# Block of two attentions, paged key cache and a LoRA feed-forward layer

A Trainium2 kernel in Tile, and a series of changes to it. Each change is traced through the code, then its result is given.

A first loop over `k in range(2 * B + 1)` computes a causal attention for 8 sequences and leaves its result transposed in the `x1T` tiles, except for the last sequence, whose tile `flip_last` fills at `u == 0` of the second loop. A second loop over `u in range(N + 1)` walks 64 units, each one key/value group of one sequence with 4 query heads, and attends over 4 gathered cache blocks plus the 128 new tokens. For units 4 and up, the Vector engine transposes keys and queries in 32x32 blocks into `flk` and `flq`; `keys_out` writes those to DRAM and `keys_in` reads them back into `kT` and `qT` with the dimension on the partitions. Matmuls fill rotating PSUM slots that the Scalar and Vector engines empty, and the sums collected in `y_acc` go through a feed-forward layer with merged adapters. Semaphores are generated from recorded tile accesses, and the SBUF and PSUM tiles of one tag share its `bufs` slots.

## The inputs

The reference program's inputs, by name, type and shape:

~~~text
x: float32 [8, 128, 512]
itok_B_3_7: int32 [8]
itok_Bx16_0_63: int32 [8, 16]
itok_B_207_1644: int32 [8]
L0_cond_weight: float32 [8, 512, 512]
L0_attn_wq: float32 [512, 512]
L0_attn_wk: float32 [512, 128]
L0_attn_wv: float32 [512, 128]
L0_attn_wo: float32 [512, 512]
L0_cond2_Wq: float32 [4096, 512]
L0_cond2_Wk: float32 [1024, 512]
L0_cond2_Wv: float32 [1024, 512]
L0_cond2_Wo: float32 [512, 4096]
L0_cond2_q_norm_w: float32 [128]
L0_cond2_k_norm_w: float32 [128]
L0_cond2_k_cache: float32 [64, 32, 8, 128]
L0_cond2_v_cache: float32 [64, 32, 8, 128]
L0_ffn_gate: float32 [8, 16]
L0_ffn_kernel: float32 [512, 512]
L0_ffn_bias: float32 [512]
L0_ffn_lora_A: float32 [16, 32, 512]
L0_ffn_lora_B: float32 [16, 512, 32]
L0_ffn_lora_A_shared: float32 [32, 512]
L0_ffn_lora_B_shared: float32 [512, 32]
~~~

## The kernel

This version passes the check below. Parts that the changes do not touch are left out, as marked.

~~~python
import math
from contextlib import ExitStack
import numpy as np
import concourse.bass as bass
import concourse.tile as tile
from concourse import mybir
from concourse._compat import with_exitstack
from concourse.masks import make_identity
F32 = mybir.dt.float32
BF16 = mybir.dt.bfloat16
I32 = mybir.dt.int32
AF = mybir.ActivationFunctionType
ALU = mybir.AluOpType
AX = mybir.AxisListType
PSUM = bass.MemoryType.PSUM
P = 128
B, S, DM = 8, 128, 512
KC = DM // P
NKV, REP = 8, 4
HD1 = 16
D2 = 128
NBLK = 4
PSIZE = 32
NLORA, RANK = 16, 32
NEG = -1.0e30
SCALE1 = HD1 ** -0.5
SCALE2 = D2 ** -0.5
EPS = 1e-6
PI = math.pi
# ... lines 30 to 32 left out
PI_IN = 3.1415925
ROUND = 12582912.0
@with_exitstack
def block_kernel(
# ... lines 37 to 46 left out
    wo1: bass.AP,
    wq2: bass.AP,
    wkv2: bass.AP,
    wo2: bass.AP,
    qn_w: bass.AP,
# ... lines 52 to 63 left out
):
    nc = tc.nc
    HALF = D2 // 2
    NK = NBLK * P + S
    lo, hi = slice(0, HALF), slice(HALF, D2)
    const = ctx.enter_context(tc.tile_pool(name="const", bufs=1))
    wpool = ctx.enter_context(tc.tile_pool(name="weights", bufs=2))
    both = ctx.enter_context(tc.tile_pool(name="both", bufs=2))
    p_tp = ctx.enter_context(tc.tile_pool(name="p_tp", bufs=2, space=PSUM))
    p_mm = ctx.enter_context(tc.tile_pool(name="p_mm", bufs=2, space=PSUM))
    p_sc = ctx.enter_context(tc.tile_pool(name="p_sc", bufs=2, space=PSUM))
    dram = ctx.enter_context(tc.tile_pool(name="dram", bufs=1, space=bass.MemoryType.DRAM))
    ctx.enter_context(tc.manual_schedule())
    def one(shape, dtype, name):
        return const.tile(shape, dtype, tag=name, name=name)
    def tile_a(shape, name):
        return both.tile(shape, F32, tag="a", name=name, bufs=9)
    ids = one([P, B], I32, "ids")
    nc.sync.dma_start(out=ids[:], in_=adapter.unsqueeze(0).to_broadcast([P, B]))
    iota_p = one([P, KC], I32, "iota_p")
    nc.gpsimd.iota(iota_p[:], pattern=[[P, KC]], base=0, channel_multiplier=1)
    iota_pf = one([P, KC], F32, "iota_pf")
    nc.vector.tensor_copy(iota_pf[:], iota_p[:])
    ident = one([P, P], F32, "ident")
    make_identity(nc, ident[:])
    idx_w = one([P, KC, B], I32, "idx_w")
    x1T = [one([P, KC, S], F32, f"x1T_{b}") for b in range(B)]
    lens_f = one([P, B], F32, "lens_f")
    minus_half = one([P, REP + 1], F32, "minus_half")
    tab_kept = dram.tile([B, P, 4, D2], F32, tag="tab", name="tab_kept")
    tabs = {}
    bias = one([P, DM], F32, "bias")
    w_eff = one([P, KC, DM], F32, "w_eff")
    a_eff = one([P, KC, B, RANK], F32, "a_eff")
    x1_kept = [dram.tile([P, DM], F32, tag=f"x1_{b}", name=f"x1_kept_{b}") for b in range(B)]
    b_kept = dram.tile([B, RANK, DM], F32, tag="b_eff", name="b_kept")
    res = {}
    oT_kept = one([P, REP, S], F32, "oT_kept")
    def load_tab(n):
        if n < N // 2:
            tabs[n] = both.tile([P, 4, D2], F32, tag="tab", name=f"tab_{n}")
            nc.sync.dma_start(out=tabs[n][:], in_=tab_kept[n % B])
    weights = {}
    def load_qkv(g):
        wq = wpool.tile([P, KC, REP * D2], F32, tag="wq", name=f"wq_{g}")
        wkv = wpool.tile([P, KC, 2 * D2], F32, tag="wkv", name=f"wkv_{g}")
        e = slice(g * REP * D2, (g + 1) * REP * D2)
        nc.sync.dma_start(out=wq[:], in_=wq2[:, e].rearrange("(c p) e -> p c e", p=P))
        nc.sync.dma_start(out=wkv[:], in_=wkv2[:, g, :].rearrange("(c p) e -> p c e", p=P))
        weights[g] = [wq, wkv]
    def load_wo(g):
        wo = wpool.tile([P, REP, DM], F32, tag="wo", name=f"wo_{g}")
        e = slice(g * REP * D2, (g + 1) * REP * D2)
        nc.sync.dma_start(out=wo[:], in_=wo2[e, :].rearrange("(r p) o -> p r o", p=P))
        weights[g].append(wo)
    units = [(2 * gp + n, b) for gp in range(NKV // 2) for b in range(B) for n in range(2)]
    N = len(units)
    st = [{} for _ in range(N)]
    masks = {}
    pairs = [{} for _ in range(N // 2)]
    def gather(n, key):
        if n >= N // 2:
            return
        gp, b = divmod(n, B)
        src, depth = {"kg": (k_cache, 2), "vg": (v_cache, 4)}[key]
        halves = pairs[n][key] = []
        for h in range(NBLK // 2):
            dst = both.tile([P, 2, 2, D2], F32, tag=key, name=f"{key}_{n}_{h}", bufs=depth)
            for c in range(2):
                at = b * NBLK + 2 * h + c
                nc.gpsimd.indirect_dma_start(
                    out=dst[:, c].rearrange("p n d -> p (n d)"),
                    out_offset=None,
                    in_=src,
                    in_offset=bass.IndirectOffsetOnAxis(ap=idx_kv[:, gp, at : at + 1], axis=0),
                )
            halves.append(dst)
    def cached(u, key, c):
        return pairs[u // 2][key][c // 2][:, c % 2, u % 2, :]
    def q_matmul(u, c):
        g, b = units[u]
        s = st[u]
        if c == 0:
            s["qp"] = p_mm.tile([P, REP, D2], F32, tag="mm", name=f"qp_{u}")
        nc.tensor.matmul(
            s["qp"][:].rearrange("p h d -> p (h d)"),
            x1T[b][:, c, :],
            weights[g][0][:, c, :],
            start=(c == 0),
            stop=(c == KC - 1),
        )
    def q_turn(u):
# ... lines 156 to 158 left out
        def table(t, cols):
            return tab[:, t, cols].unsqueeze(1).to_broadcast([P, REP, cols.stop - cols.start])
        s["ss"] = both.tile([P, REP + 1], F32, tag="ss", name=f"ss_{u}")
# ... lines 162 to 164 left out
        def turn():
            nc.vector.tensor_tensor(qa[:], qp[:], table(0, slice(0, D2)), ALU.mult)
            nc.vector.tensor_tensor(qb[:, :, lo], qp[:, :, hi], table(1, lo), ALU.mult)
            nc.vector.tensor_tensor(qb[:, :, hi], qp[:, :, lo], table(1, hi), ALU.mult)
            nc.gpsimd.tensor_tensor(qa[:], qa[:], qb[:], ALU.add)
            nc.scalar.activation(sq[:], qp[:], AF.Square)
        def squares():
            nc.vector.tensor_reduce(s["ss"][:, :REP], sq[:], AX.X, ALU.add)
        return turn, squares
    def kv_matmul(u, c):
        g, b = units[u]
        s = st[u]
        if c == 0:
            pool, tag = (p_tp, "tp") if u else (p_mm, "mm")
            s["kp"] = pool.tile([P, 2 * D2], F32, tag=tag, name=f"kvp_{u}")
        nc.tensor.matmul(
            s["kp"][:], x1T[b][:, c, :], weights[g][1][:, c, :], start=(c == 0), stop=(c == KC - 1)
        )
    def kv_turn(u):
        s = st[u]
        kp, ss, tab = s["kp"], s["ss"], tabs[u // 2]
        junk = both.tile([P, D2], F32, tag="junk", name=f"junk_{u}", bufs=1)
        nc.scalar.activation(junk[:], kp[:, :D2], AF.Square, accum_out=ss[:, REP:])
        vo = both.tile([P, D2], F32, tag="vo", name=f"vo_{u}", bufs=7)
        nc.scalar.copy(vo[:], kp[:, D2:])
        ka = both.tile([P, D2], F32, tag="ka", name=f"ka_{u}", bufs=3)
        kb = both.tile([P, D2], F32, tag="kb", name=f"kb_{u}")
        nc.vector.tensor_tensor(ka[:], kp[:, :D2], tab[:, 2, :], ALU.mult)
        nc.vector.tensor_tensor(kb[:, lo], kp[:, hi], tab[:, 3, lo], ALU.mult)
        nc.vector.tensor_tensor(kb[:, hi], kp[:, lo], tab[:, 3, hi], ALU.mult)
        nc.gpsimd.tensor_tensor(ka[:], ka[:], kb[:], ALU.add)
        s |= {"ka": ka, "vo": vo}
    def norms(u):
        s = st[u]
        ss, ka = s["ss"], s["ka"]
        nc.vector.tensor_scalar(ss[:], ss[:], 1.0 / D2, EPS, ALU.mult, ALU.add)
        rs = both.tile([P, REP + 1], F32, tag="rs", name=f"rs_{u}")
        nc.gpsimd.tensor_tensor(rs[:], ss[:], minus_half[:], ALU.pow)
        nq = both.tile([P, REP], F32, tag="nq", name=f"nq_{u}", bufs=6)
        nc.vector.tensor_scalar(nq[:], rs[:, :REP], -SCALE2, None, ALU.mult)
        nc.vector.tensor_scalar(ka[:], ka[:], rs[:, REP:], None, ALU.mult)
        s["nq"] = nq
    def queries(u):
        s = st[u]
        tp = p_tp.tile([P, REP, S], F32, tag="tp", name=f"qTp_{u}")
        for r in range(REP):
            nc.tensor.transpose(tp[:, r, :], s["qa"][:, r, :], ident[:])
        qT = tile_a([P, REP, S], f"qT_{u}")
        nc.scalar.copy(qT[:], tp[:])
        s["qT"] = [qT[:, r, :] for r in range(REP)]
    def keys(u):
        s = st[u]
        tp = p_tp.tile([P, NBLK, P], F32, tag="tp", name=f"kgTp_{u}")
        for c in range(NBLK):
            nc.tensor.transpose(tp[:, c, :], cached(u, "kg", c), ident[:])
        kT = tile_a([P, NBLK * 4, 32], f"kT_{u}")
        nc.scalar.copy(kT[:].rearrange("p k j -> p (k j)"), tp[:].rearrange("p c k -> p (c k)"))
        s["kT"] = kT[:].rearrange("p (c a) j -> p c a j", a=4)
    def own_keys(u):
        s = st[u]
        tp = p_tp.tile([P, S], F32, tag="tp", name=f"kTp_{u}")
        nc.tensor.transpose(tp[:], s["ka"][:], ident[:])
        kTo = both.tile([P, S], F32, tag="kTo", name=f"kTo_{u}")
        nc.scalar.copy(kTo[:], tp[:])
        s["kTo"] = kTo[:].rearrange("p (a j) -> p a j", j=32)
    with (
        tc.tile_pool(name="p1w", bufs=1) as p1w,
        tc.tile_pool(name="p1", bufs=2) as p1,
    ):
        wq_sb = p1w.tile([P, KC, REP * P], F32, tag="wq_sb", name="wq_sb")
        wk_sb = p1w.tile([P, KC, P], F32, tag="wk_sb", name="wk_sb")
        wv_sb = p1w.tile([P, KC, P], F32, tag="wv_sb", name="wv_sb")
        wo_sb = wpool.tile([P, REP, DM], F32, tag="wo", name="wo_sb")
        xss, cws = {}, {}
        def load_x(b):
            if b < B:
                xss[b] = p1.tile([P, DM], F32, tag="xs", name=f"xs_{b}", bufs=4)
                queue = nc.gpsimd if b in (2, 3) else nc.sync
                queue.dma_start(out=xss[b][:], in_=x[b])
        def gather_w(b):
            if b < B:
                cws[b] = [tile_a([P, DM], f"cw_{b}_{c}") for c in range(KC)]
                for c in range(KC):
                    nc.gpsimd.indirect_dma_start(
                        out=cws[b][c][:],
                        out_offset=None,
                        in_=cond_w,
                        in_offset=bass.IndirectOffsetOnAxis(ap=idx_w[:, c, b : b + 1], axis=0),
                    )
        load_x(0)
        lens = p1w.tile([P, B], I32, tag="lens", name="lens")
        nc.sync.dma_start(out=lens[:], in_=seqlens.unsqueeze(0).to_broadcast([P, B]))
        freq = both.tile([P, D2 // 2], F32, tag="junk", name="freq", bufs=1)
        nc.sync.dma_start(out=freq[:], in_=inv_freq.unsqueeze(0).to_broadcast([P, D2 // 2]))
        iota_s = one([P, 1], I32, "iota_s")
        for n in range(4):
            nc.gpsimd.iota(
                iota_s[n * PSIZE : (n + 1) * PSIZE, :],
                pattern=[[0, 1]],
# ... lines 264 to 266 left out
        odd = p1w.tile([P, 2], F32, tag="odd", name="odd")
# ... lines 268 to 270 left out
        vpad = [
            p1w.tile([P, 4, 2, 2, HD1], F32, tag=f"vpad_{n}", name=f"vpad_{n}") for n in range(2)
# ... lines 273 to 279 left out
        eye_f = p1w.tile([P, 32], F32, tag="eye_f", name="eye_f")
# ... lines 281 to 283 left out
        eye32 = p1w.tile([P, 4, 32], BF16, tag="eye32", name="eye32")
        nc.vector.tensor_copy(eye32[:], eye_f[:].unsqueeze(1).to_broadcast([P, 4, 32]))
        row = p1w.tile([P, 1], I32, tag="row", name="row")
        for n in range(4):
            nc.gpsimd.iota(
                row[32 * n : 32 * n + 32, :], pattern=[[0, 1]], base=0, channel_multiplier=1
            )
        row_f = p1w.tile([P, 1], F32, tag="row_f", name="row_f")
        nc.vector.tensor_copy(row_f[:], row[:])
        ahead = both.tile([P, 4, P], I32, tag="a", name="ahead", bufs=9)
        nc.gpsimd.iota(ahead[:], pattern=[[-32, 4], [1, P]], base=0, channel_multiplier=0)
        ahead_f = tile_a([P, 4, P], "ahead_f")
        nc.vector.tensor_copy(ahead_f[:], ahead[:])
        causal = p1w.tile([P, 4, P], BF16, tag="causal", name="causal")
        nc.vector.tensor_scalar(causal[:], ahead_f[:], row_f[:], NEG, ALU.is_lt, ALU.mult)
        gather_w(0)
        nc.gpsimd.dma_start(out=wq_sb[:], in_=wq1.rearrange("(c p) e -> p c e", p=P))
        gather_w(1)
        nc.gpsimd.dma_start(out=wo_sb[:], in_=wo1.rearrange("(r p) e -> p r e", p=P))
        load_x(2)
        load_x(3)
        for sb, src in ((wk_sb, wk1), (wv_sb, wv1)):
            nc.sync.dma_start(out=sb[:], in_=src.rearrange("(c p) e -> p c e", p=P))
        pages = p1w.tile([P, B * NBLK], I32, tag="pages", name="pages")
        for n in range(4):
            nc.sync.dma_start(
                out=pages[n * PSIZE : (n + 1) * PSIZE, :],
                in_=table[n : n + 1].rearrange("n b k -> n (b k)").to_broadcast([PSIZE, B * NBLK]),
            )
        load_x(1)
        wn = [both.tile([P, D2], F32, tag="kb", name=f"wn_{n}") for n in range(2)]
        nc.sync.dma_start(out=wn[0][:], in_=qn_w.unsqueeze(0).to_broadcast([P, D2]))
        nc.sync.dma_start(out=wn[1][:], in_=kn_w.unsqueeze(0).to_broadcast([P, D2]))
        idx_kv = one([P, NKV // 2, B * NBLK], I32, "idx_kv")
        def indices():
            iota_sf = one([P, 1], F32, "iota_sf")
            nc.vector.tensor_copy(iota_sf[:], iota_s[:])
            nc.vector.tensor_scalar(
                idx_kv[:, 0, :], pages[:], float(PSIZE * NKV // 2), iota_sf[:], ALU.mult, ALU.add
            )
            for g in range(1, NKV // 2):
                nc.vector.tensor_scalar(
                    idx_kv[:, g, :], idx_kv[:, 0, :], float(g), None, ALU.add
                )
        trig = {}
        def angles():
            fr = p1.tile([P, B, D2 // 2], F32, tag="pT", name="ang_f", bufs=5)
            kf = p1.tile([P, B, D2 // 2], F32, tag="pT", name="ang_k", bufs=5)
            for n, key in enumerate(("sin", "cos")):
                trig[key] = x1T[B - 1 - n][:].rearrange("p c (h d) -> p (c h) d", d=HALF)
            pos = p1.tile([P, B], F32, tag="pos", name="pos", bufs=1)
# ... lines 335 to 339 left out
            nc.vector.tensor_scalar(kf[:], kf[:], ROUND, None, ALU.subtract)
            for part in (TWO_PI_1, TWO_PI_2, TWO_PI_3):
                nc.vector.scalar_tensor_tensor(fr[:], kf[:], -part, fr[:], ALU.mult, ALU.add)
            nc.vector.tensor_scalar(kf[:], fr[:], PI / 2, -2 * PI, ALU.is_gt, ALU.mult)
            nc.vector.scalar_tensor_tensor(kf[:], fr[:], PI / 2, kf[:], ALU.add, ALU.add)
# ... lines 345 to 347 left out
        tab_all = p1w.tile([P, B, 4, D2], F32, tag="tab_all", name="tab_all")
        def tables(n):
            ca, sa = tab_all[:, :, 2 * n, :], tab_all[:, :, 2 * n + 1, :]
            for here, there in ((lo, hi), (hi, lo)):
                w_here = wn[n][:, here].unsqueeze(1).to_broadcast([P, B, HALF])
                w_there = wn[n][:, there].unsqueeze(1).to_broadcast([P, B, HALF])
                nc.gpsimd.tensor_tensor(ca[:, :, here], trig["cos"], w_here, ALU.mult)
                nc.gpsimd.tensor_tensor(sa[:, :, here], trig["sin"], w_there, ALU.mult)
            nc.gpsimd.tensor_scalar(sa[:, :, lo], sa[:, :, lo], -1.0, None, ALU.mult)
        merge = {}
        def merge_loads():
# ... lines 359 to 365 left out
            for key, src in (("las", lora_as), ("lbs", lora_bs)):
                merge[key] = p1.tile([RANK, DM], F32, tag=key, name=key, bufs=1)
                nc.sync.dma_start(out=merge[key][:], in_=src)
            merge["gc"] = p1.tile([P, 4, B], F32, tag="gc", name="gc", bufs=1)
# ... lines 370 to 374 left out
        def merge_gates():
            sel = p1.tile([P, RANK], F32, tag="sel", name="sel", bufs=1)
# ... lines 377 to 379 left out
            gs = [
                p1.tile([P, 2, B * RANK], F32, tag=f"gs_{n}", name=f"gs_{n}", bufs=1) for n in range(2)
# ... lines 382 to 390 left out
        def merge_a(i):
            ps = p_mm.tile([P, 512], F32, tag="mm", name=f"aeff_{i}")
            for c in range(4):
                nc.tensor.matmul(
                    ps[:, : B * RANK],
                    merge["la"][c][:, i * P : (i + 1) * P],
                    merge["gs"][c],
                    start=(c == 0),
                    stop=(c == 3),
                )
            nc.vector.tensor_copy(a_eff[:, i].rearrange("p b r -> p (b r)"), ps[:, : B * RANK])
        def merge_b(h):
            ps = p_mm.tile([P, 512], F32, tag="mm", name=f"beff_{h}")
# ... lines 404 to 416 left out
        def merge_w(i):
            ps = p_mm.tile([P, 512], F32, tag="mm", name=f"weff_{i}")
            nc.tensor.matmul(
                ps[:],
                merge["las"][:, i * P : (i + 1) * P],
                merge["lbs"][:],
                start=True,
                stop=True,
            )
            nc.vector.tensor_tensor(w_eff[:, i, :], ps[:], w_eff[:, i, :], ALU.add)
        xT, hT, qT, kbd = {}, {}, {}, {}
        def transposed(src, name):
            tp = p_tp.tile([P, 4, P], F32, tag="tp", name=name)
            for c in range(4):
                nc.tensor.transpose(tp[:, c, :], src[:, c * P : (c + 1) * P], ident[:])
            return tp
        def flip_x(b):
            tp = transposed(xss[b], f"xTp_{b}")
            xT[b] = both.tile([P, KC, S], F32, tag="kg", name=f"xT_{b}", bufs=2)
            nc.scalar.copy(xT[b][:], tp[:])
        def condition(b):
            hp = p_mm.tile([P, KC, S], F32, tag="mm", name=f"hp_{b}")
# ... lines 439 to 449 left out
            hT[b] = both.tile([P, KC, S], F32, tag="vg", name=f"hT_{b}", bufs=4)
            (nc.vector.tensor_copy if b else nc.scalar.copy)(hT[b][:], hp[:])
        def new_q(b):
            return p_mm.tile([P, REP, S], F32, tag="mm", name=f"qp1_{b}")
        def project_q(b, ps, heads):
            for r in heads:
                for c in range(KC):
                    nc.tensor.matmul(
                        ps[:, r, :],
                        wq_sb[:, c, r * P : (r + 1) * P],
                        hT[b][:, c, :],
                        start=(c == 0),
                        stop=(c == KC - 1),
                    )
        def keep_q(b, ps):
            qT[b] = p1.tile([P, REP, S], F32, tag="qT1", name=f"qT1_{b}")
            nc.vector.tensor_scalar(qT[b][:], ps[:], SCALE1, None, ALU.mult)
        def project_k(b):
            ps = p_mm.tile([P, 2, P], F32, tag="mm", name=f"kvp1_{b}")
            for c in range(KC):
                nc.tensor.matmul(
                    ps[:, 0, :], wk_sb[:, c, :], hT[b][:, c, :], start=(c == 0), stop=(c == KC - 1)
                )
            return ps
        def project_v(b, ps):
            for c in range(KC):
                nc.tensor.matmul(
                    ps[:, 1, :], hT[b][:, c, :], wv_sb[:, c, :], start=(c == 0), stop=(c == KC - 1)
                )
        def keep_k(b, ps):
            kbd[b] = p1.tile([P, 2, S], F32, tag="kbd", name=f"kbd_{b}")
            for half in range(2):
                nc.scalar.activation(
                    kbd[b][:, half, :], ps[:, 0, :], AF.Copy, scale=odd[:, half : half + 1]
                )
        def keep_v(b, ps):
            for half in range(2):
                nc.scalar.copy(
                    vpad[b % 2][:, :, half, half, :],
                    ps[:, 1, :].rearrange("p (j h d) -> p j h d", h=2, d=HD1)[:, :, half, :],
                )
        H = [{} for _ in range(2 * B)]
        def scores1(k):
            b, hb = divmod(k, 2)
            h = H[k]
            h["sc"] = [
                p_sc.tile([P, 2, 4 * S], F32, tag="sc", name=f"sc1_{k}_{n}") for n in range(2)
            ]
            for c in range(4):
                for j in range(4):
                    rows = slice(32 * j, 32 * j + 32)
                    nc.tensor.matmul(
                        h["sc"][j // 2][:, j % 2, :].rearrange("p (n t) -> p n t", n=4)[
# ... lines 503 to 509 left out
            for rr in range(2):
                for j in range(4):
                    rows = slice(32 * j, 32 * j + 32)
                    nc.tensor.matmul(
                        h["sc"][j // 2][:, j % 2, rr * 2 * S : (rr + 1) * 2 * S],
                        qT[b][rows, 2 * hb + rr, :],
                        kbd[b][rows].rearrange("p h t -> p (h t)"),
                        start=False,
                        stop=(rr == 1),
                    )
            h["nm"] = p1.tile([P, 2, 8], F32, tag="nm1", name=f"nm1_{k}")
# ... lines 521 to 529 left out
        def exps1(k, n):
            h = H[k]
            pr = p1.tile([P, 8, S], F32, tag="pr1", name=f"pr1_{k}_{n}", bufs=4)
            sc = h["sc"][n][:].rearrange("p j (h t) -> p (j h) t", t=S)
            for m in range(8):
                nc.scalar.activation(
                    pr[:, m, :], sc[:, m, :], AF.Exp, bias=h["nm"][:, n, m : m + 1]
                )
            h["pr"].append(pr)
        def divide1(k, n):
            h = H[k]
            sums = p1.tile([P, 8], F32, tag="sums1", name=f"sums1_{k}_{n}", bufs=4)
            pr = h["pr"][n]
            nc.vector.tensor_reduce(sums[:], pr[:], AX.X, ALU.add)
            nc.vector.reciprocal(sums[:], sums[:])
            nc.gpsimd.tensor_tensor(
                pr[:], pr[:], sums[:].unsqueeze(2).to_broadcast([P, 8, S]), ALU.mult
            )
        def flip_p(k, j, copy):
            h = H[k]
            tp = p_tp.tile([P, 2, 2, S], F32, tag="tp", name=f"pT1p_{k}_{j}")
# ... lines 551 to 557 left out
            pT = p1.tile([P, 2, 2 * S], F32, tag="pT", name=f"pT1_{k}_{j}", bufs=5)
            copy(pT[:], tp[:].rearrange("p h r t -> p h (r t)"))
            h[f"pT_{j}"] = pT
        oT = {}
        def values1(k):
            b, hb = divmod(k, 2)
            h = H[k]
            if hb == 0:
                oT[b] = p1.tile([P, REP, S], F32, tag="oT1", name=f"oT1_{b}") if b + 1 < B else oT_kept
            ps = p_mm.tile([P, 2 * S], F32, tag="mm", name=f"o1_{k}")
# ... lines 568 to 580 left out
        def out_proj1(b):
            ps = p_mm.tile([P, DM], F32, tag="mm", name=f"att1_{b}")
            for r in range(REP):
                nc.tensor.matmul(
                    ps[:], oT[b][:, r, :], wo_sb[:, r, :], start=(r == 0), stop=(r == REP - 1)
                )
            x1[b] = p1.tile([P, DM], F32, tag="x1", name=f"x1_{b}")
            nc.vector.tensor_tensor(x1[b][:], ps[:], xss[b][:], ALU.add)
            nc.sync.dma_start(out=x1_kept[b][:], in_=x1[b][:])
        def flip_x1(b):
            tp = transposed(x1[b], f"x1Tp_{b}")
            nc.scalar.copy(x1T[b][:], tp[:])
        by_vector, by_scalar = nc.vector.tensor_copy, nc.scalar.copy
        flip_x(0)
        turns = angles()
# ... lines 596 to 607 left out
        for k in range(2 * B + 1):
# ... lines 609 to 612 left out
            if hb == 0:
# ... lines 614 to 624 left out
                if k == 2 * B:
                    queries(0)
                if k:
                    flip_p(last, 0, by_vector)
# ... lines 629 to 651 left out
                if k == 2 * B - 4:
                    merge_gates()
            else:
                if b >= 1:
                    out_proj1(b - 1)
# ... lines 657 to 662 left out
                if more:
                    ps = new_q(b + 1)
                    project_q(b + 1, ps, range(REP - 1))
                else:
                    for c in range(KC):
                        q_matmul(0, c)
                    for part in q_turn(0):
                        part()
                    for c in range(KC):
                        kv_matmul(0, c)
                flip_p(last, 2, by_scalar)
                flip_p(last, 3, by_vector)
                if more:
                    project_q(b + 1, ps, (REP - 1,))
                    keep_q(b + 1, ps)
                else:
                    kv_turn(0)
                    norms(0)
# ... lines 681 to 690 left out
                elif b == 2:
                    tables(1)
                    nc.sync.dma_start(
                        out=tab_kept[:].rearrange("b p t d -> p b (t d)"),
                        in_=tab_all[:].rearrange("p b t d -> p b (t d)"),
                    )
                    load_tab(0)
                    load_tab(1)
                    nc.gpsimd.memset(minus_half[:], -0.5)
                elif b == 3:
                    load_qkv(1)
# ... lines 702 to 704 left out
                if b == 4:
                    nc.sync.dma_start(out=bias[:], in_=ffn_b.unsqueeze(0).to_broadcast([P, DM]))
                    merge_loads()
        keys(0)
        own_keys(0)
        for i in range(2, KC):
            merge_w(i)
    p2c = ctx.enter_context(tc.tile_pool(name="p2c", bufs=1))
    p2 = ctx.enter_context(tc.tile_pool(name="p2", bufs=2))
    place = p2c.tile([P, NK], F32, tag="place", name="place")
    place_i = p2.tile([P, NBLK * P], I32, tag="pr", name="place_i", bufs=4)
    nc.gpsimd.iota(place_i[:], pattern=[[1, NBLK * P]], base=0, channel_multiplier=0)
    nc.vector.tensor_copy(place[:, : NBLK * P], place_i[:])
    nc.gpsimd.memset(place[:, NBLK * P :], -3.0e38)
    y_acc = [p2c.tile([P, DM], F32, tag=f"y_{b}", name=f"y_{b}") for b in range(B)]
    x_last = p2c.tile([P, DM], F32, tag="res", name="x_last")
    nc.sync.dma_start(out=x_last[:], in_=x[B - 1])
    def out_proj_last():
        ps = p_mm.tile([P, DM], F32, tag="mm", name="att1_last")
        for r in range(REP):
            nc.tensor.matmul(
                ps[:], oT_kept[:, r, :], wo_sb[:, r, :], start=(r == 0), stop=(r == REP - 1)
            )
        x1 = tile_a([P, DM], "x1_last")
        nc.vector.tensor_tensor(x1[:], ps[:], x_last[:], ALU.add)
        nc.sync.dma_start(out=x1_kept[B - 1][:], in_=x1[:])
        return x1
    def flip_last(x1):
        tp = p_tp.tile([P, KC, S], F32, tag="tp", name="x1Tp_last")
        for c in range(KC):
            nc.tensor.transpose(tp[:, c, :], x1[:, c * P : (c + 1) * P], ident[:])
        nc.scalar.copy(x1T[B - 1][:], tp[:])
    FLAT = ["p b m c i -> p b (m c i)", "p b i r m -> p b (i r m)"]
    def turn_keys(n):
        flk = p2.tile([P, 4, 2, NBLK + 1, 32], F32, tag="flk", name=f"flk_{n}", bufs=1)
        for h, half in enumerate(pairs[n]["kg"]):
            for m in range(2):
                nc.vector.transpose(
                    flk[:, :, m, 2 * h : 2 * h + 2, :].rearrange("p b c i -> p c b i"),
                    half[:, :, m, :],
                )
        kT = p2.tile([P, 4, 2, NBLK + 1, 32], F32, tag="kT2", name=f"kT2_{n}")
        pairs[n]["fl"] = [flk, p2.tile([P, 4, 32, REP, 2], F32, tag="flq", name=f"flq_{n}", bufs=1)]
        qT = p2.tile([P, 4, 32, REP, 2], F32, tag="qT2", name=f"qT2_{n}")
        pairs[n]["to"] = [kT, qT]
        for m in range(2):
            s = st[2 * n + m]
            s["kT"] = kT[:, :, m, :NBLK].rearrange("p a c i -> p c a i")
            s["qT"] = [
                qT[:, :, :, r].rearrange("p a i m -> p (a i) m")[:, :, m] for r in range(REP)
            ]
            s["kTo"] = kT[:, :, m, NBLK]
    def turn_ahead(v):
        (flk, flq), m = pairs[v // 2]["fl"], v % 2
        nc.vector.transpose(
            flq[:, :, :, :, m].rearrange("p b i r -> p r b i"),
            st[v]["qa"][:].rearrange("p r d -> p (r d)"),
        )
        nc.vector.transpose(flk[:, :, m, NBLK], st[v]["ka"][:])
    def keys_out(n):
        pairs[n]["dr"] = []
        for k, fl in enumerate(pairs[n]["fl"]):
            kept = dram.tile([P, 4, 320 - 64 * k], F32, tag=f"fl{k}", name=f"kept{k}_{n}", bufs=2)
            nc.sync.dma_start(out=kept[:], in_=fl[:].rearrange(FLAT[k]))
            pairs[n]["dr"].append(kept)
    def keys_in(n):
        for k, to in enumerate(pairs[n]["to"]):
            kept = pairs[n]["dr"][k][:].rearrange("(a j) b x -> j b a x", j=32)
            for b in range(4):
                nc.sync.dma_start(
                    out=to[32 * b : 32 * b + 32].rearrange(FLAT[k]),
                    in_=kept[:, b],
                )
    def pair_keys(u):
        if u == 2:
            turn_keys(2)
            turn_ahead(4)
        if 1 < u < N - 2:
            if u % 2 == 0:
                turn_ahead(u + 3)
                keys_out(u // 2 + 1)
            else:
                keys_in(u // 2 + 1)
    def scores(u, between, after):
        s = st[u]
        b = units[u][1]
        nm = p2.tile([P, REP], F32, tag="nm", name=f"nm_{u}")
        sums = p2.tile([P, REP], F32, tag="sums", name=f"sums_{u}")
        mask = p2.tile([P, NK], F32, tag="mask", name=f"mask_{u}", bufs=1)
        nc.vector.tensor_scalar(mask[:], place[:], lens_f[:, b : b + 1], NEG, ALU.is_ge, ALU.mult)
        s["flips"] = p2.tile([P, 4, NBLK + 1, REP, 32], F32, tag="flips", name=f"fl_{u}", bufs=1)
        prs = []
        def divide(r):
            nc.vector.reciprocal(sums[:, r : r + 1], sums[:, r : r + 1])
            nc.scalar.activation(prs[r][:], prs[r][:], AF.Copy, scale=sums[:, r : r + 1])
        def turn(r):
            nc.vector.transpose(
                s["flips"][:, :, :, r, :].rearrange("p b c j -> p c b j"), prs[r][:]
            )
        for r in range(REP):
            sc = p_sc.tile([P, 1024], F32, tag="sc", name=f"sc_{u}_{r}")
            nc.tensor.matmul(
                sc[:, : NBLK * P].rearrange("p (c a j) -> p c a j", c=NBLK, j=32),
                s["qT"][r],
                s["kT"],
                start=True,
                stop=True,
            )
            nc.tensor.matmul(
                sc[:, NBLK * P : NK].rearrange("p (a j) -> p a j", j=32),
                s["qT"][r],
                s["kTo"],
                start=True,
# ... lines 818 to 820 left out
            pr = p2.tile([P, NK], F32, tag="pr", name=f"pr_{u}_{r}", bufs=4)
# ... lines 822 to 838 left out
            )
            prs.append(pr)
            if r:
                divide(r - 1)
# ... lines 843 to 846 left out
        s["pT"] = p2.tile([P, 4, NBLK + 1, REP, 32], F32, tag="pT2", name=f"pT_{u}")
# ... lines 848 to 852 left out
        for a in range(4):
            for k in range(4):
                nc.sync.dma_start(
                    out=s["pT"][32 * k : 32 * k + 32, a].rearrange("i c r j -> i (c r j)"),
                    in_=s["flips"][32 * a : 32 * a + 32, k].rearrange("i c r j -> i (c r j)"),
                )
    def flips_last(u, heads):
        s = st[u]
        for r in heads:
            for n, blocks in enumerate((range(NBLK), range(NBLK, NBLK + 1))):
                tp = p_tp.tile([P, 4, P], F32, tag="tp", name=f"prT_{u}_{r}_{n}")
                for c in blocks:
                    nc.tensor.transpose(
                        tp[:, c % NBLK, :], s["prs"][r][:, c * P : (c + 1) * P], ident[:]
                    )
                (nc.vector.tensor_copy, nc.scalar.copy)[(r + n) % 2](
                    s["pT"][:, :, blocks[0] : blocks[-1] + 1, r, :].rearrange("p a c j -> p c a j"),
                    tp[:, : len(blocks), :].rearrange("p c (a j) -> p c a j", j=32),
                )
    def values(u):
        s = st[u]
        ops = [p_sc.tile([P, 1024], F32, tag="sc", name=f"op_{u}_{h}") for h in range(2)]
        s["oT"] = tile_a([P, REP, S], f"oT_{u}")
        for h in range(2):
            for c in range(NBLK + 1):
                nc.tensor.matmul(
                    ops[h][:, : 2 * S],
                    cached(u, "vg", c) if c < NBLK else s["vo"][:],
                    s["pT"][:, :, c, 2 * h : 2 * h + 2, :].rearrange("p a r j -> p a (r j)"),
                    start=(c == 0),
                    stop=(c == NBLK),
                )
        for h in range(2):
# ... lines 886 to 889 left out
    def out_proj(u, r):
        g, b = units[u]
        s = st[u]
        if r == 0:
            s["yp"] = p_mm.tile([P, DM], F32, tag="mm", name=f"yp_{u}")
# ... lines 895 to 898 left out
        if r == REP - 1:
            if g == 0:
                nc.scalar.copy(y_acc[b][:], yp[:])
            else:
                nc.vector.tensor_tensor(y_acc[b][:], yp[:], y_acc[b][:], ALU.add)
    def out_proj_turned(u, before):
        g, b = units[u]
        yp = p_mm.tile([P, KC, S], F32, tag="mm", name=f"yp_{u}")
# ... lines 907 to 916 left out
    def ffn_flip(b):
        tp = p_tp.tile([P, KC, S], F32, tag="tp", name=f"yTp_{b}")
        for c in range(KC):
            nc.tensor.transpose(tp[:, c, :], y_acc[b][:, c * P : (c + 1) * P], ident[:])
        yT = tile_a([P, KC, S], f"yT_{b}")
        nc.scalar.copy(yT[:], tp[:])
        return yT
    def ffn_loads(b):
        t = p2c.tile([P, DM], F32, tag="res", name=f"res_{b}")
        nc.sync.dma_start(out=t[:], in_=x1_kept[b][:])
        nc.gpsimd.tensor_tensor(t[:], t[:], bias[:], ALU.add)
        b_rep = p2c.tile([P, DM], F32, tag="b_rep", name=f"b_rep_{b}")
        for n in range(KC):
            nc.sync.dma_start(out=b_rep[n * RANK : (n + 1) * RANK, :], in_=b_kept[b])
        res[b] = t, b_rep
    def ffn_lora(b, yT):
        axp = p_mm.tile([P, DM], F32, tag="mm", name=f"axp_{b}")
# ... lines 934 to 941 left out
        ax = tile_a([P, S], f"ax_{b}")
        nc.scalar.copy(ax[:], axp[:, :S])
        return ax
    def ffn(b, yT, ax):
        t, b_rep = res[b]
        fp = p_mm.tile([P, DM], F32, tag="mm", name=f"fp_{b}")
        for c in range(KC):
            nc.tensor.matmul(fp[:], yT[:, c, :], w_eff[:, c, :], start=(c == 0), stop=False)
        nc.tensor.matmul(fp[:], ax[:], b_rep[:], start=False, stop=True)
        ob = tile_a([P, DM], f"ob_{b}")
        nc.vector.tensor_tensor(ob[:], fp[:], t[:], ALU.add)
        nc.sync.dma_start(out=out[b], in_=ob[:])
    pending = []
    first = (NKV // 2 - 1) * 2 * B
    for u in range(N + 1):
        now, last = u < N, 1 <= u <= N
        ahead = {0: [1, 2, 3], 1: [4, 5]}.get(u, [u + 4] if u + 4 < N else [])
        def between(r):
            if ahead:
                for c in ((), (0,), (1,), (2, 3))[r]:
                    q_matmul(ahead[0], c)
                if r == REP - 1:
                    after[:] = q_turn(ahead[0])
        def project(v):
            for c in range(KC):
                q_matmul(v, c)
            for part in q_turn(v):
                part()
            for c in range(KC):
                kv_matmul(v, c)
            kv_turn(v)
# ... lines 973 to 981 left out
        if u == N:
            flipped.append((B - 1, ffn_flip(B - 1)))
        if last:
            values(u - 1)
# ... lines 986 to 991 left out
        if u == 0:
            queries(1)
            keys(1)
        if u == 1:
            keys(2)
            keys(3)
        if u > 2 and u % 2 and u // 2 + 2 < N // 2:
            turn_keys(u // 2 + 2)
# ... lines 1000 to 1014 left out
        if u == 0:
            project(2)
            flip_last(x1_last)
            own_keys(1)
            norms(2)
            project(3)
            queries(2)
            own_keys(2)
            norms(3)
            load_tab(2)
# ... lines 1025 to 1072 left out
):
# ... lines 1074 to 1109 left out
    for name, v in laid.items():
        v = np.ascontiguousarray(v)
        arrays[f"in_{name}_dram"] = v
        args.append(
            nc.dram_tensor(
# ... lines 1115 to 1117 left out
    args.append(nc.dram_tensor("out_dram", (B, S, DM), F32, kind="ExternalOutput").ap())
# ... lines 1119 to 1122 left out
~~~

## The check

Each version is built for the chip and then run in the instruction-level simulator with its race detector on. The run must end, and the outputs must be finite and agree with the reference within bounds. A version can fail by a data race (a PSUM bank conflict among them), a semaphore race, a deadlock, NaN or inf, wrong values, a read of memory that it has not written, or a refusal by the build. The simulator fills memory that was never written with NaN and refuses most reads of bytes that still belong to an earlier tile. Tile gives a tile its slot at its first write; tiles of one tag take their slots in the order in which the code first writes them, while other ready work may be reordered; a deadlock over slots is found when the kernel is built.

## Change 1, to the kernel above

~~~diff
--- before.py
+++ after.py
@@ -757,7 +757,7 @@
     def turn_ahead(v):
         (flk, flq), m = pairs[v // 2]["fl"], v % 2
         nc.vector.transpose(
-            flq[:, :, :, :, m].rearrange("p b i r -> p r b i"),
+            flq[:, :, :, :, m].rearrange("p b r i -> p r b i"),
             st[v]["qa"][:].rearrange("p r d -> p (r d)"),
         )
         nc.vector.transpose(flk[:, :, m, NBLK], st[v]["ka"][:])
~~~

The change renames two axes in the view of `flq` that `turn_ahead` passes to `nc.vector.transpose`, from `p b i r` to `p b r i`, and leaves the tile's shape alone. Two things are to be checked: whether the output view still walks heads, blocks and positions in the order of `qa`'s columns, and whether `keys_out` and `keys_in` deliver to `qT` the layout that `s["qT"]` reads.

`flq` is `[P, 4, 32, REP, 2]`, so `flq[:, :, :, :, m]` has sizes 4, 32 and 4 behind the partition. `p b r i -> p r b i` binds `r` to the 32 positions and `i` to the 4 heads, and the view is `[P, 32, 4, 4]`. The source `p (r d)` has 512 columns as well, so the counts match. Column k of `qa` is head k // 128, block k % 128 // 32; after the block transpose it holds token k % 32. The view puts it at position k // 16, block k % 16 // 4, head k % 4. Column 128, head 1's token 0, lands at position 8 of head 0; column 1, head 0's token 1, lands at position 0 of head 1.

`keys_out` and `keys_in` both flatten by `FLAT[1]`, which gives `qT[32b+j, a, i, r, m] = flq[32a+j, b, i, r, m]`. `s["qT"]` takes the head from that fourth axis, so delivery agrees with the reader and carries the misplacement unchanged. All 512 places are written, so the numbers are finite, but from unit 4 on `scores` multiplies mixed heads, tokens and dimensions with `s["kT"]`.

Verdict: it gives wrong values.

Result: the version gave wrong values.

~~~text
output 0 (8, 128, 512): relative error 5.145e-02 (under 2e-2 is asked for); farthest at (7, 59, 61): 0.9919905662536621 for 0.3844990134239197
~~~

## Change 2, to the kernel above

~~~diff
--- before.py
+++ after.py
@@ -743,38 +743,47 @@
                     flk[:, :, m, 2 * h : 2 * h + 2, :].rearrange("p b c i -> p c b i"),
                     half[:, :, m, :],
                 )
+        flq = p2.tile([P, 4, REP, 32, 2], F32, tag="flq", name=f"flq_{n}", bufs=1)
         kT = p2.tile([P, 4, 2, NBLK + 1, 32], F32, tag="kT2", name=f"kT2_{n}")
-        pairs[n]["fl"] = [flk, p2.tile([P, 4, 32, REP, 2], F32, tag="flq", name=f"flq_{n}", bufs=1)]
-        qT = p2.tile([P, 4, 32, REP, 2], F32, tag="qT2", name=f"qT2_{n}")
+        qT = p2.tile([P, REP, 4, 32, 2], F32, tag="qT2", name=f"qT2_{n}")
+        pairs[n]["fl"] = [flk, flq]
         pairs[n]["to"] = [kT, qT]
         for m in range(2):
             s = st[2 * n + m]
             s["kT"] = kT[:, :, m, :NBLK].rearrange("p a c i -> p c a i")
-            s["qT"] = [
-                qT[:, :, :, r].rearrange("p a i m -> p (a i) m")[:, :, m] for r in range(REP)
-            ]
+            s["qT"] = [qT[:, r].rearrange("p a i m -> p (a i) m")[:, :, m] for r in range(REP)]
             s["kTo"] = kT[:, :, m, NBLK]
     def turn_ahead(v):
         (flk, flq), m = pairs[v // 2]["fl"], v % 2
         nc.vector.transpose(
-            flq[:, :, :, :, m].rearrange("p b i r -> p r b i"),
+            flq[:, :, :, :, m].rearrange("p b r i -> p r b i"),
             st[v]["qa"][:].rearrange("p r d -> p (r d)"),
         )
         nc.vector.transpose(flk[:, :, m, NBLK], st[v]["ka"][:])
     def keys_out(n):
-        pairs[n]["dr"] = []
-        for k, fl in enumerate(pairs[n]["fl"]):
-            kept = dram.tile([P, 4, 320 - 64 * k], F32, tag=f"fl{k}", name=f"kept{k}_{n}", bufs=2)
-            nc.sync.dma_start(out=kept[:], in_=fl[:].rearrange(FLAT[k]))
-            pairs[n]["dr"].append(kept)
+        flk, flq = pairs[n]["fl"]
+        kk = dram.tile([P, 4, 320], F32, tag="kk", name=f"k_kept_{n}", bufs=2)
+        kq = dram.tile([32, 4 * REP, 4, 64], F32, tag="kq", name=f"q_kept_{n}", bufs=2)
+        nc.sync.dma_start(out=kk[:], in_=flk[:].rearrange("p b m c i -> p b (m c i)"))
+        for a in range(4):
+            nc.sync.dma_start(
+                out=kq[:, :, a],
+                in_=flq[32 * a : 32 * a + 32].rearrange("p b r i m -> p (b r) (i m)"),
+            )
+        pairs[n]["dr"] = [kk, kq]
     def keys_in(n):
-        for k, to in enumerate(pairs[n]["to"]):
-            kept = pairs[n]["dr"][k][:].rearrange("(a j) b x -> j b a x", j=32)
-            for b in range(4):
-                nc.sync.dma_start(
-                    out=to[32 * b : 32 * b + 32].rearrange(FLAT[k]),
-                    in_=kept[:, b],
-                )
+        kT, qT = pairs[n]["to"]
+        kk, kq = pairs[n]["dr"]
+        for b in range(4):
+            part = slice(32 * b, 32 * b + 32)
+            nc.sync.dma_start(
+                out=kT[part].rearrange("p a m c i -> p a (m c i)"),
+                in_=kk[:].rearrange("(a j) b x -> j b a x", j=32)[:, b],
+            )
+            nc.sync.dma_start(
+                out=qT[part].rearrange("p r a i m -> p (r a i m)"),
+                in_=kq[:, REP * b : REP * b + REP].rearrange("j r a x -> j (r a x)"),
+            )
     def pair_keys(u):
         if u == 2:
             turn_keys(2)
~~~

The change puts heads ahead of positions in `flq` and ahead of token blocks in `qT`, and moves queries through a new DRAM tile `kq` with its own DMAs. Two things are to be checked: whether each query element lands in `qT` where `s["qT"]` reads it after `turn_ahead`, `keys_out` and `keys_in`, and whether the four writes covering `kq` are complete before `keys_in` reads it.

`flq` is now `p b r i m`, and `p b r i -> p r b i` walks 4 heads, 4 blocks and 32 positions, the column order of `qa`. The block transpose gives `flq[32a+j, b, r, i, m] = qa[32a+i, r, 32b+j]`. In `keys_out` both sides of a `kq` DMA are `[32, 16, 64]`, so `kq[j, 4b+r, a, 2i+m]` holds that element. `keys_in` reads 4 rows from `REP * b` in the order r, a, x, 1,024 elements, into `p (r a i m)`. So `qT[32b+j, r, a, i, m]` holds head r, token 32a+i, dimension 32b+j, and `qT[:, r]` with `(a i)` reads exactly this.

Each write fills one `a` of `kq`; each read in `keys_in` spans all four, so it overlaps all four writes. The Trainium skill's page on DMA says that a shared queue does not order such a pair, and that the full completion increment does. The recorded read-after-write dependences put that wait before every read. `pair_keys` issues `keys_out(2)` at unit 2 and `keys_in(2)` at unit 3.

Verdict: it passes the check.

Result: the version passed the check.

## Change 3, on top of change 2

~~~diff
--- before.py
+++ after.py
@@ -734,7 +734,6 @@
         for c in range(KC):
             nc.tensor.transpose(tp[:, c, :], x1[:, c * P : (c + 1) * P], ident[:])
         nc.scalar.copy(x1T[B - 1][:], tp[:])
-    FLAT = ["p b m c i -> p b (m c i)", "p b i r m -> p b (i r m)"]
     def turn_keys(n):
         flk = p2.tile([P, 4, 2, NBLK + 1, 32], F32, tag="flk", name=f"flk_{n}", bufs=1)
         for h, half in enumerate(pairs[n]["kg"]):
@@ -743,10 +742,9 @@
                     flk[:, :, m, 2 * h : 2 * h + 2, :].rearrange("p b c i -> p c b i"),
                     half[:, :, m, :],
                 )
-        flq = p2.tile([P, 4, REP, 32, 2], F32, tag="flq", name=f"flq_{n}", bufs=1)
         kT = p2.tile([P, 4, 2, NBLK + 1, 32], F32, tag="kT2", name=f"kT2_{n}")
-        qT = p2.tile([P, REP, 4, 32, 2], F32, tag="qT2", name=f"qT2_{n}")
-        pairs[n]["fl"] = [flk, flq]
+        pairs[n]["fl"] = [flk, p2.tile([P, 4, 32, REP, 2], F32, tag="flq", name=f"flq_{n}", bufs=1)]
+        qT = p2.tile([P, 4, 32, REP, 2], F32, tag="qT2", name=f"qT2_{n}")
         pairs[n]["to"] = [kT, qT]
         for m in range(2):
             s = st[2 * n + m]
~~~

The change deletes `FLAT` and gives `flq` and `qT` the shape `[P, 4, 32, REP, 2]` again in `turn_keys`, leaving the views and DMAs as they are. Two things are to be checked: whether the source and destination of each `kq` DMA in `keys_out` and `keys_in` agree in shape, and whether `qT[:, r]` in `s["qT"]` selects one head's queries.

With `flq` as `[P, 4, 32, REP, 2]`, `p (b r) (i m)` in `keys_out` yields `[32, 128, 8]` against `[32, 16, 64]` for `kq[:, :, a]`. The shapes differ, but each side names 1,024 elements per partition, and in element order offset k of `flq` still goes to `kq[j, k // 64, a, k % 64]`. In `keys_in` both sides are `[32, 1024]`.

`qT[:, r]` is now `[P, 32, 4, 2]`, the 256 elements from offset 256r. Merging its two middle axes gives 128 rows of 2, the same bytes as one head's queries in the version it starts from.

What decides is earlier, in `turn_ahead`. There `p b r i -> p r b i` binds `r` to 32 and `i` to 4, so element k of the transpose goes to offset 256 (k % 16 // 4) + 8 (k // 16) + 2 (k % 4) + m. The DMAs need 256 (k % 128 // 32) + 64 (k // 128) + 2 (k % 32) + m. For k = 4 that is 256 + m instead of 8 + m: head 0's token 4 in block 0 is read as token 0 in block 1. The scores from unit 4 on contract mixed tokens and dimensions.

Verdict: it gives wrong values.

Result: the version gave wrong values.

~~~text
output 0 (8, 128, 512): relative error 4.559e-02 (under 2e-2 is asked for); farthest at (5, 6, 384): 0.9703822135925293 for 0.7008596062660217
~~~

## Change 4, to the kernel above

~~~diff
--- before.py
+++ after.py
@@ -743,21 +743,39 @@
                     flk[:, :, m, 2 * h : 2 * h + 2, :].rearrange("p b c i -> p c b i"),
                     half[:, :, m, :],
                 )
+        flq = p2.tile([P, 4, REP, 32, 2], F32, tag="flq", name=f"flq_{n}", bufs=1)
+        pairs[n]["fl"] = [flk, flq]
+        turned_tiles(n)
+    def turned_tiles(n):
         kT = p2.tile([P, 4, 2, NBLK + 1, 32], F32, tag="kT2", name=f"kT2_{n}")
-        pairs[n]["fl"] = [flk, p2.tile([P, 4, 32, REP, 2], F32, tag="flq", name=f"flq_{n}", bufs=1)]
-        qT = p2.tile([P, 4, 32, REP, 2], F32, tag="qT2", name=f"qT2_{n}")
+        qT = p2.tile([P, REP, 4, 32, 2], F32, tag="qT2", name=f"qT2_{n}")
         pairs[n]["to"] = [kT, qT]
-        for m in range(2):
+        for m in range(2) if n else (1,):
             s = st[2 * n + m]
             s["kT"] = kT[:, :, m, :NBLK].rearrange("p a c i -> p c a i")
-            s["qT"] = [
-                qT[:, :, :, r].rearrange("p a i m -> p (a i) m")[:, :, m] for r in range(REP)
-            ]
+            s["qT"] = [qT[:, r].rearrange("p a i m -> p (a i) m")[:, :, m] for r in range(REP)]
             s["kTo"] = kT[:, :, m, NBLK]
+    def flip_keys(v):
+        if v == 1 or v % 2 == 0:
+            turned_tiles(v // 2)
+        nc.scalar.copy(
+            pairs[v // 2]["to"][0][:, :, v % 2, :NBLK].rearrange("p a c i -> p c a i"),
+            keys(v)[:].rearrange("p c (a i) -> p c a i", i=32),
+        )
+    def flip(v):
+        nc.scalar.copy(
+            pairs[v // 2]["to"][1][:, :, :, :, v % 2].rearrange("p r a i -> p r (a i)"),
+            queries(v)[:],
+        )
+    def flip_own(v):
+        nc.scalar.copy(
+            pairs[v // 2]["to"][0][:, :, v % 2, NBLK],
+            own_keys(v).rearrange("p (a i) -> p a i", i=32),
+        )
     def turn_ahead(v):
         (flk, flq), m = pairs[v // 2]["fl"], v % 2
         nc.vector.transpose(
-            flq[:, :, :, :, m].rearrange("p b i r -> p r b i"),
+            flq[:, :, :, :, m].rearrange("p b r i -> p r b i"),
             st[v]["qa"][:].rearrange("p r d -> p (r d)"),
         )
         nc.vector.transpose(flk[:, :, m, NBLK], st[v]["ka"][:])
~~~

The change reorders the axes of `flq` and `qT`, splits `turned_tiles` out of `turn_keys`, and adds `flip_keys`, `flip` and `flip_own`. Two things are to be checked: whether `keys_out` and `keys_in`, still using `FLAT[1]`, put each query where the new `s["qT"]` views read it, and whether every unit's `kT`, `qT` and `kTo` views refer to tiles filled before `scores`.

`turn_ahead` writes `flq[32a+j, b, r, i, m] = qa[32a+i, r, 32b+j]`. In `keys_out`, `FLAT[1]` only merges the last three axes, so `kept[32a+j, b]` holds 256 elements in the order r, i, m. In `keys_in` the destination `qT[32b : 32b + 32]` has axes `REP`, 4, 32, 2; `FLAT[1]` keeps the first of them and merges the rest, giving `[32, 4, 256]`. The source `kept[:, b]` is `[32, 4, 256]` with `a` second. So `a` lands on the axis of heads and r on the axis of token blocks. Head 1's token 5 goes to `qT[:, 0, 1, 5]`, which `s["qT"][0]` reads as token 37 of head 0; head 0's token 37 takes the place of head 1's token 5.

The printed calls of `turn_keys` pass 2 or `u // 2 + 2` with u at least 3, so `turned_tiles` sets views for both m. `keys_in` covers all 128 partitions of `kT` and `qT`, for pair n at unit 2n - 1. These tiles are filled in time.

Of the 16 pairs of head and token block, 12 are exchanged, so `scores` computes rows for the wrong queries.

Verdict: it gives wrong values.

Result: the version gave wrong values.

~~~text
output 0 (8, 128, 512): relative error 4.492e-02 (under 2e-2 is asked for); farthest at (2, 74, 330): 0.1348094642162323 for 0.56617271900177
~~~
